# A change to a kernel

A Trainium2 kernel in raw Bass. Each change is traced through the code before it is run; then its result is given, and at the end why.

## The inputs

From the reference program:

~~~python
kernel_name = 'mk_recurrent_d1_jaxref_r4_9e49bf'
~~~

The reference program's inputs, by name, type and shape:

~~~text
L0_attn_hidden_states: float32 [4, 512, 512]
L0_attn_slope_rate: float32 [16, 1, 1]
L0_attn_w_qkv: float32 [6144, 512]
L0_attn_w_gate: float32 [2048, 512]
L0_attn_w_out: float32 [512, 2048]
L0_attn_norm_w: float32 [2048]
L0_ffn_router_weight: float32 [64, 512]
L0_ffn_router_bias: float32 [64]
L0_ffn_expert_bias: float32 [64, 512]
~~~

## The kernel

This version passes the check below.

~~~python
from contextlib import ExitStack
import numpy as np
import concourse.bass as bass
from concourse import mybir
ALU = mybir.AluOpType
ACT = mybir.ActivationFunctionType
F32 = mybir.dt.float32
F32R = mybir.dt.float32r
AX = mybir.AxisListType.X
P = 128
B, N, H = 4, 512, 512
NH, HD = 16, 128
KT = H // P
PAIRS = NH // 2
E = 64
TOP = 8
NX = 6
TAKEN = -3e38
WARM = 3
LN_EPS = 1e-5
RMS_EPS = 1e-6
QK0, VV, QK1, GG, OO = range(5)
QK = (QK0, QK1)
C = 2 * P
PART = 33
ROW = P + 8 * PART
class Lane:
    def __init__(self, sem):
        self.sem, self.count, self.queue, self.known = sem, 0, [], {}
    def wait_list(self, after):
        need = {}
        for ev in after:
            lane, v, _ = ev
            if self.known.get(lane, 0) >= v:
                continue
            if any(o is not ev and o[2].get(lane, 0) >= v and (o[0], o[1]) != (lane, v) for o in after):
                continue
            need[lane] = max(need.get(lane, 0), v)
        for lane, v, known in after:
            for k, kv in known.items():
                if self.known.get(k, 0) < kv:
                    self.known[k] = kv
            if self.known.get(lane, 0) < v:
                self.known[lane] = v
        return [(lane.sem, v) for lane, v in need.items()]
    def do(self, make, *after, mark=True):
        self.queue.append((self.wait_list([a for a in after if a]), make, (self.sem, 1) if mark else None))
        if not mark:
            return None
        self.count += 1
        known = dict(self.known)
        known[self] = self.count
        return (self, self.count, known)
    def dma(self, port, out, in_, *after):
        def make(eng):
            return eng.dma_start(out, in_)
        self.queue.append((self.wait_list([a for a in after if a]), make, (port.sem, 16)))
        port.count += 16
        known = dict(self.known)
        known[port] = port.count
        return (port, port.count, known)
    def play(self, eng):
        for waits, make, inc in self.queue:
            for sem, v in waits:
                eng.wait_ge(sem, v)
            ins = make(eng)
            if inc:
                ins.then_inc(*inc)
class Port:
    def __init__(self, sem):
        self.sem, self.count = sem, 0
class Ring:
    def __init__(self, n):
        self.free = [(i, ()) for i in range(n)]
    def take(self):
        return self.free.pop(0)
    def give(self, i, *evs):
        self.free.append((i, evs))
def build(nc, x, w, slope, norm_w, rw, rb, eb, ident_in, steps_in, out):
    gscr = nc.dram_tensor("gscr", (B * N, H), F32, kind="Internal").ap()
    dscr = nc.dram_tensor("dscr", (NH, ROW), F32, kind="Internal").ap()
    dtab = nc.dram_tensor("dtab", (NH, P, N), F32, kind="Internal").ap()
    with ExitStack() as ctx:
        def sb(name, shape, dt=F32):
            return ctx.enter_context(nc.sbuf_tensor(name, shape, dt))
        def sem(name):
            return ctx.enter_context(nc.semaphore(name))
        xh, xl = sb("xh", [P, 3, KT, N], F32R), sb("xl", [P, 3, KT, N], F32R)
        wh, wl = sb("wh", [P, 5, 1024], F32R), sb("wl", [P, 5, 1024], F32R)
        vh, vl = sb("vh", [P, 4, 256], F32R), sb("vl", [P, 4, 256], F32R)
        qh, ql = sb("qh", [P, N], F32R), sb("ql", [P, N], F32R)
        kh, kl = sb("kh", [P, 2, P], F32R), sb("kl", [P, 2, P], F32R)
        ph, pl = sb("ph", [P, 2, C], F32R), sb("pl", [P, 2, C], F32R)
        dh, dl = sb("dh", [P, 2, C], F32R), sb("dl", [P, 2, C], F32R)
        kvh, kvl = sb("kvh", [P, P], F32R), sb("kvl", [P, P], F32R)
        zh, zl = sb("zh", [P, 2, N], F32R), sb("zl", [P, 2, N], F32R)
        rhl = sb("rhl", [P, KT, 2 * E], F32R)
        eh, el = sb("eh", [P, H], F32R), sb("el", [P, H], F32R)
        whl, wT = sb("whl", [P, 2 * E], F32R), sb("wT", [P, P], F32R)
        qf, kf, vf = sb("qf", [P, N]), sb("kf", [P, N]), sb("vf", [P, 4, 512])
        pf, kt = sb("pf", [P, 2, P]), sb("kt", [P, 2, 2, P])
        raw = sb("raw", [P, 2, 1024])
        T = sb("T", [P, 4, N])
        D = sb("D", [P, 2, 2, N])
        sg = sb("sg", [P, 2, N])
        yacc = sb("yacc", [P, 2, 4, H])
        ss = sb("ss", [P, 2, N])
        sq = sb("sq", [P, 2, N])
        xs = sb("xs", [P, NX, H])
        lg = sb("lg", [P, 4, E])
        ex = sb("ex", [P, 4, E])
        en = sb("en", [P, 4, E])
        rest = sb("rest", [P, E])
        wt = sb("wt", [P, E])
        ident = sb("ident", [P, P])
        ebase = sb("ebase", [P, PART])
        mhalf = sb("mhalf", [P, 4])
        ones = sb("ones", [P, 1])
        dexp = sb("dexp", [P, PART])
        dval = sb("dval", [P, PART])
        dzero = sb("dzero", [NH, P])
        sl = sb("sl", [P, 1])
        nw = sb("nw", [P, NH])
        rbias = sb("rbias", [P, 1])
        st = sb("st", [P, 4, 6])
        mv = sb("mv", [P, 16, 2])
        ve = sb("ve", [P, 16])
        rstd = sb("rstd", [P, 16])
        mx = sb("mx", [P, 4])
        top = sb("top", [P, TOP])
        es = sb("es", [P, 4])
        s8 = sb("s8", [P, 1])
        ra = sb("ra", [P, 16, 2])
        vo = sb("vo", [P, 2, 4])
        ro = sb("ro", [P, 2, 4])
        psR = ctx.enter_context(nc.psum_tensor("psR", [P, 4, 512], F32))
        psS = ctx.enter_context(nc.psum_tensor("psS", [P, 1536], F32))
        psO = ctx.enter_context(nc.psum_tensor("psO", [P, 512], F32))
        pe, act, dve, pool = (Lane(sem(n)) for n in ("pe_done", "act_done", "dve_done", "pool_done"))
        sp = Lane(None)
        xs_port = [Port(sem(f"xs{i}")) for i in range(NX)]
        raw_port = [Port(sem(f"raw{i}")) for i in range(2)]
        d_port = [Port(sem(f"d{i}")) for i in range(2)]
        y_port = [[Port(sem(f"y{i}_{t}")) for t in range(4)] for i in range(2)]
        dscr_port = Port(sem("dscr_w"))
        def once(name, dst, src, *after):
            return sp.dma(Port(sem(name)), dst, src, *after)
        ring = Ring(4)
        tring = Ring(4)
        xring = Ring(NX)
        rring = Ring(2)
        sqring = Ring(2)
        def f32(ap):
            return ap.bitcast(F32)
        def mm(o, l, r, start, stop):
            return lambda e: e.matmul(o, l, r, start=start, stop=stop)
        def group(o, ops, after, then={}):
            for i, (l, r) in enumerate(ops):
                ev = pe.do(mm(o, l, r, i == 0, i == len(ops) - 1), *(after if i == 0 else ()), *then.get(i, ()),
                           mark=i == len(ops) - 1)
            return ev
        ln_ev = {}
        def load_x(tt):
            i, free = xring.take()
            return i, sp.dma(xs_port[i], xs[:, i, :], x[tt * P:(tt + 1) * P, :], *free)
        def moments(tt, i, ld):
            return dve.do(lambda v: v.bn_stats(st[:, tt % 4, :], xs[:, i, :]), ld)
        def spread(tt, e):
            e = dve.do(lambda v: v.bn_aggr(mv[:, tt, :], st[:, tt % 4, :]), e)
            e = dve.do(lambda v: v.tensor_scalar(ve[:, tt:tt + 1], mv[:, tt, 1:2], LN_EPS, None, ALU.add), e)
            ln_ev[tt] = pool.do(lambda g: g.tensor_tensor(rstd[:, tt:tt + 1], ve[:, tt:tt + 1], mhalf[:, 0:1],
                                                          ALU.pow), e, mhalf_ev)
        def stat(tt, i, ld):
            spread(tt, moments(tt, i, ld))
        def normalise(tt, i, ld):
            return dve.do(lambda v: v.tensor_scalar(xs[:, i, :], xs[:, i, :], mv[:, tt, 0:1], rstd[:, tt:tt + 1],
                                                    ALU.subtract, ALU.mult), ld, ln_ev[tt])
        x_ready, x_hi, x_used = {}, {}, {}
        def turn(i, nx, in_psO=False):
            bank, free = (None, o_free[0]) if in_psO else ring.take()
            dst = psO if in_psO else psR[:, bank, :]
            for k in range(KT):
                ev = pe.do(lambda e, k=k: e.transpose(dst[:, k * P:(k + 1) * P], xs[:, i, k * P:(k + 1) * P],
                                                      ident[:, :]), *((nx, ident_ev) + free if k == 0 else ()),
                           mark=k == KT - 1)
            xring.give(i, ev)
            return bank, ev
        def place(tt, bank, ev, slot, prev_use=None):
            t = tt % 4
            src = (psO[:, :] if bank is None else psR[:, bank, :]).rearrange("p (k t) -> p k t", k=KT)
            dh, dl = xh[:, slot, :, t * P:(t + 1) * P], xl[:, slot, :, t * P:(t + 1) * P]
            hi = act.do(lambda a: a.activation(dh, src, ACT.Copy), ev, prev_use)
            lo = dve.do(lambda v: v.tensor_sub(dl, src, f32(dh)), hi)
            if bank is None:
                o_free[0] = (lo,)
            else:
                ring.give(bank, lo)
            x_ready[slot] = x_ready[(slot, t)] = lo
            x_hi[(slot, t)] = hi
        def xpose(tt, i, nx, slot, prev_use=None):
            place(tt, *turn(i, nx), slot, prev_use)
        seq = list(range(PAIRS)) + list(range(PAIRS - 2, -1, -1))
        to_load = [(0, p) for p in (VV, QK0, GG, QK1, OO)]
        to_load += [(wi, p) for wi in range(1, len(seq)) for p in (VV, QK0, GG, QK1, OO)]
        w_ready, w_hi, w_used, loaded = {}, {}, {}, {}
        def load_piece():
            if to_load:
                wi, piece = to_load.pop(0)
                i, free = rring.take()
                loaded[(wi, piece)] = i, sp.dma(raw_port[i], raw[:, i, :], w[seq[wi], piece], *free)
        def split_half(wi, piece, c):
            i, ld = loaded[(wi, piece)]
            cs = slice(c * 512, c * 512 + 512)
            w_hi[(piece, c)] = hi = act.do(lambda e: e.activation(wh[:, piece, cs], raw[:, i, cs], ACT.Copy),
                                           ld, w_used.get(piece))
            w_ready[(piece, c)] = lo = dve.do(
                lambda e: e.tensor_sub(wl[:, piece, cs], raw[:, i, cs], f32(wh[:, piece, cs])), hi)
            if c == 1:
                rring.give(i, lo)
                load_piece()
        def split_piece(wi, piece):
            split_half(wi, piece, 0)
            split_half(wi, piece, 1)
        d_ready, d_used = {}, {}
        dtab_ev = {}
        def spread_decay(p0, p1):
            n = 2 * (p1 - p0)
            port = Port(sem(f"dtab{p0}"))
            for o, (off, step) in enumerate(((P, -1), (P + 1, 0))):
                src = bass.AP(tensor=dscr.tensor, offset=2 * p0 * ROW + off, ap=[[ROW, n], [step, P], [1, C]])
                ev = sp.dma(port, dtab[2 * p0:2 * p1, :, o * C:o * C + C], src, *dscr_ev)
            for p in range(p0, p1):
                dtab_ev[p] = ev
        def load_decay(wi):
            p = seq[wi]
            d_ready[wi] = sp.dma(d_port[wi % 2], D[:, wi % 2, :, :],
                                 dtab[2 * p:2 * p + 2].rearrange("h j t -> j h t"), *d_used.get(wi - 2, ()), dtab_ev[p])
        def project(slot, piece, off):
            bank, free = ring.take()
            ws = [slice(off + k * P, off + (k + 1) * P) for k in range(KT)]
            ops = [(wh[:, piece, ws[k]], xh[:, slot, k, :]) for k in range(KT)]
            ops += [(wh[:, piece, ws[k]], xl[:, slot, k, :]) for k in range(KT)]
            ops += [(wl[:, piece, ws[k]], xh[:, slot, k, :]) for k in range(KT)]
            ev = group(psR[:, bank, :], ops, (x_ready[slot], w_ready[(piece, off // 512)]) + free)
            w_used[piece] = x_used[slot] = ev
            return bank, ev
        owed = []
        def settle():
            while owed:
                owed.pop(0)()
        def silu(bank, ev, dst, src, hi_ap, lo_ap, done):
            t, free = tring.take()
            e = act.do(lambda a: a.activation(T[:, t, :], psR[:, bank, :], ACT.Sigmoid), ev, *free)
            e = dve.do(lambda v: v.tensor_mul(dst, psR[:, bank, :], T[:, t, :]), e)
            ring.give(bank, e)
            tring.give(t, e)
            if done == "q":
                ready["qf"] = e
            settle()
            def split():
                hi = act.do(lambda a: a.activation(hi_ap, src, ACT.Copy), e)
                ready[done] = dve.do(lambda v: v.tensor_sub(lo_ap, src, f32(hi_ap)), hi)
            owed.append(split)
        ready = {}
        def vslot(s, t):
            return s % 2 * 2 + (t >= 2)
        def values(s, t0, slot):
            bank, free = ring.take()
            for j in range(2):
                tk = slice((t0 + j) * P, (t0 + j + 1) * P)
                wv = [slice(k * 256, k * 256 + 256) for k in range(KT)]
                ops = [(xh[:, slot, k, tk], wh[:, VV, wv[k]]) for k in range(KT)]
                ops += [(xh[:, slot, k, tk], wl[:, VV, wv[k]]) for k in range(KT)]
                ops += [(xl[:, slot, k, tk], wh[:, VV, wv[k]]) for k in range(KT)]
                if s == 0 and t0 == j == 0:
                    then = {0: (x_hi[(slot, 0)], w_hi[(VV, 0)]), 2: (w_hi[(VV, 1)],),
                            4: (w_ready[(VV, 1)],), 8: (x_ready[(slot, 0)],)}
                else:
                    then = {0: (x_ready[(slot, t0 + j)], w_ready[(VV, 1)])}
                ev = group(psR[:, bank, j * 256:j * 256 + 256], ops, free if j == 0 else (), then)
            w_used[VV] = x_used[slot] = ev
            i = vslot(s, t0)
            silu(bank, ev, vf[:, i, :], vf[:, i, 0:256], vh[:, i, :], vl[:, i, :], ("v", s, t0 // 2))
        s_free, kt_free, kv_free = [()], [()], [()]
        def scores(u, done):
            for t in range(2):
                turned = pe.do(lambda e, t=t: e.transpose(psS[:, 1024 + t * P:1024 + t * P + P], kf[:, t * P:t * P + P],
                                                          ident[:, :]),
                               *((ready["k"], *kt_free[0]) if t == 0 else ()), mark=t == 1)
            for c in range(2):
                ts = slice(c * C + P, c * C + C)
                last = group(psS[:, 512 + c * P:512 + c * P + P], [(kf[:, ts], qf[:, ts])],
                             (ready["qf"], *s_free[0], *kv_free[0]) if c == 0 else ())
            if u > 0:
                last = state(u - 1, p_ready[u - 1])
            for c in range(2):
                qs = slice(c * C, c * C + C)
                ops = [(kh[:, c, :], qh[:, qs]), (kh[:, c, :], ql[:, qs]), (kl[:, c, :], qh[:, qs])]
                wide = group(psS[:, qs], ops, (done,) if c == 0 else ())
            return wide, last, turned
        def decayed(u, evs, wi, hh):
            wide, last, turned = evs
            tab, ready_d = D[:, wi % 2, hh, :], d_ready[wi]
            for k in range(2):
                end = C - 1 - k * P
                key = act.do(lambda a, k=k, end=end: a.activation(kt[:, u % 2, k, :],
                                                                  psS[:, 1024 + k * P:1024 + k * P + P],
                                                                  ACT.Copy, scale=tab[:, end:end + 1]), turned, ready_d)
            kt_free[0] = (key,)
            t, free = tring.take()
            src = psS[:, 0:512].rearrange("p (c t) -> p c t", c=2)
            dst = T[:, t, :].rearrange("p (c t) -> p c t", c=2)
            e = dve.do(lambda v: v.tensor_mul(dst, src, tab[:, 0:C].unsqueeze(1).to_broadcast([P, 2, C])),
                       wide, ready_d, *free)
            settle()
            hi = act.do(lambda a: a.activation(ph[:, :, :], dst, ACT.Copy), e)
            src_f = psS[:, 512:768].rearrange("p (c t) -> p c t", c=2)
            f = dve.do(lambda v: v.tensor_mul(pf[:, :, :], src_f, tab[:, 0:P].unsqueeze(1).to_broadcast([P, 2, P])),
                       last, *kv_free[0])
            s_free[0] = (f,)
            lo = dve.do(lambda v: v.tensor_sub(pl[:, :, :], dst, f32(ph[:, :, :])), hi)
            tring.give(t, lo)
            t2, free = tring.take()
            q = dve.do(lambda v: v.tensor_mul(T[:, t2, 0:C], qf[:, C:], tab[:, C:2 * C]), *free)
            d_used[wi] = key, q
            hi = act.do(lambda a: a.activation(dh[:, u % 2, :], T[:, t2, 0:C], ACT.Copy), q)
            q = dve.do(lambda v: v.tensor_sub(dl[:, u % 2, :], T[:, t2, 0:C], f32(dh[:, u % 2, :])), hi)
            tring.give(t2, q)
            return {"wide": lo, "last": f, "key": key, "query": q}
        def state(u, done):
            s, hh = divmod(u, 2)
            o = psS[:, 768:896]
            ops = [(kt[:, u % 2, k, :], vf[:, vslot(s, 0), k * 256 + hh * P:k * 256 + hh * P + P]) for k in range(2)]
            ev = group(o, ops, (done["key"], ready[("v", s, 0)]))
            hi = act.do(lambda a: a.activation(kvh[:, :], o, ACT.Copy), ev)
            done["state"] = lo = dve.do(lambda v: v.tensor_sub(kvl[:, :], o, f32(kvh[:, :])), hi)
            kv_free[0] = (lo,)
            return ev
        o_free, sg_free, ss_ev = [()], {}, {}
        def mix_chunks(s, hh, done):
            hs = slice(hh * P, hh * P + P)
            for c in range(2):
                i, qs = vslot(s, 2 * c), slice(c * C, c * C + C)
                ops = [(vh[:, i, hs], ph[:, c, :]), (vl[:, i, hs], ph[:, c, :]), (vh[:, i, hs], pl[:, c, :])]
                for j, (l, r) in enumerate(ops):
                    pe.do(mm(psO[:, qs], l, r, c == 0 and j == 0, False),
                          *((done["wide"], ready[("v", s, c)]) if j == 0 else ()),
                          *(o_free[0] if c == 0 and j == 0 else ()), mark=False)
            for c in range(2):
                i = vslot(s, 2 * c)
                ev = pe.do(mm(psO[:, c * C + P:c * C + C], vf[:, i, 256 + hh * P:256 + hh * P + P], pf[:, c, :],
                              False, False), done["last"], mark=c == 1)
            return ev
        def mix_state(u, done):
            d = u % 2
            ops = [(kvh[:, :], dh[:, d, :]), (kvl[:, :], dh[:, d, :]), (kvh[:, :], dl[:, d, :])]
            for j, (l, r) in enumerate(ops):
                ev = pe.do(mm(psO[:, C:], l, r, False, j == 2), *((done["state"], done["query"]) if j == 0 else ()),
                           mark=j == 2)
            return ev
        def gated(u, s, hh, head, ev, sig, first):
            t, free = tring.take()
            z = dve.do(lambda v: v.scalar_tensor_tensor(T[:, t, :], psO[:, :], nw[:, head:head + 1],
                                                        sg[:, u % 2, :], ALU.mult, ALU.mult),
                       ev, sig, nw_ev, *free)
            sg_free[u] = z
            def split():
                hi = act.do(lambda a: a.activation(zh[:, hh, :], T[:, t, :], ACT.Copy), z)
                ready["z"] = lo = dve.do(lambda v: v.tensor_sub(zl[:, hh, :], T[:, t, :], f32(zh[:, hh, :])), hi)
                tring.give(t, lo)
            settle()
            if u == 2 * S - 1:
                split()
            else:
                owed.append(split)
            j, qfree = sqring.take()
            q = act.do(lambda a: a.activation(sq[:, j, :], psO[:, :], ACT.Square), z, *qfree)
            o_free[0] = (z, q)
            y = s % 2
            if first:
                a = pool.do(lambda g: g.tensor_copy(ss[:, y, :], sq[:, j, :]), q, ss_ev.get(y))
            else:
                lane = dve if u == 2 * S - 1 else pool
                a = lane.do(lambda g: g.tensor_add(ss[:, y, :], ss[:, y, :], sq[:, j, :]), q, ss_ev.get(y))
            ss_ev[y] = a
            sqring.give(j, a)
        def gate(u, slot, hh):
            bank, ev = project(slot, GG, hh * 512)
            e = act.do(lambda a: a.activation(sg[:, u % 2, :], psR[:, bank, :], ACT.Sigmoid), ev, sg_free.get(u - 2))
            ring.give(bank, e)
            return e
        y_ev = {}
        def rms(y):
            for t in range(4):
                ev = pe.do(mm(psO[:, t:t + 1], ss[:, y, t * P:(t + 1) * P], ones[:, :], True, True),
                           *((ss_ev[y], ones_ev) + o_free[0] if t == 0 else ()), mark=t == 3)
            ss_ev[y] = ev
            e = dve.do(lambda v: v.tensor_scalar(vo[:, y, :], psO[:, 0:4], 1.0 / (NH * HD), RMS_EPS,
                                                 ALU.mult, ALU.add), ev)
            o_free[0] = (e,)
            rms_ev[y] = pool.do(lambda g: g.tensor_tensor(ro[:, y, :], vo[:, y, :], mhalf[:, :], ALU.pow),
                                e, mhalf_ev)
        rms_ev, held = {}, {}
        def out_tile(bank, t, heads, after):
            tk = slice(t * P, (t + 1) * P)
            for hh in heads:
                wo = slice(hh * 512, hh * 512 + 512)
                ops = [(zh[:, hh, tk], wh[:, OO, wo]), (zh[:, hh, tk], wl[:, OO, wo]), (zl[:, hh, tk], wh[:, OO, wo])]
                for j, (l, r) in enumerate(ops):
                    ev = pe.do(mm(psR[:, bank, :], l, r, hh == 0 and j == 0, hh == 1 and j == 2),
                               *(after if hh == heads[0] and j == 0 else ()), mark=j == 2)
            w_used[OO] = ev
            return ev
        def add_tile(y, t, bank, ev, first):
            acc = yacc[:, y, t, :]
            if first:
                e = dve.do(lambda v: v.tensor_copy(acc, psR[:, bank, :]), ev, y_ev.get((y, t)))
            else:
                e = dve.do(lambda v: v.tensor_add(acc, psR[:, bank, :], acc), ev, y_ev.get((y, t)))
            ring.give(bank, e)
            y_ev[(y, t)] = e
        def project_out(y, first):
            for t in range(4):
                bank, free = ring.take()
                ev = out_tile(bank, t, (0, 1), (ready["z"], w_ready[(OO, 1)]) + free)
                add_tile(y, t, bank, ev, first)
        def fetch(tt, where=xs):
            rows = slice(tt * P, (tt + 1) * P)
            if where is D:
                i, used = len(seq) % 2, d_used[len(seq) - 2]
                sp.dma(d_port[i], D[:, i, 0, :], x[rows, :], *used)
                ld = sp.dma(d_port[i], D[:, i, 1, :], gscr[rows, :], g_ev[tt], *used)
                held[tt] = D[:, i, 0, :], D[:, i, 1, :], (ld,), lambda e: None
            elif where is raw:
                i, free = rring.take()
                ld = sp.dma(raw_port[i], raw[:, i, 0:512], x[rows, :], *free)
                ld = sp.dma(raw_port[i], raw[:, i, 512:1024], gscr[rows, :], g_ev[tt], *free)
                held[tt] = raw[:, i, 0:512], raw[:, i, 512:1024], (ld,), lambda e: rring.give(i, e)
            else:
                i, ldx = load_x(tt)
                j, free = xring.take()
                ldg = sp.dma(xs_port[j], xs[:, j, :], gscr[rows, :], g_ev[tt], *free)
                def give(e):
                    xring.give(i, e)
                    xring.give(j, e)
                held[tt] = xs[:, i, :], xs[:, j, :], (ldx, ldg), give
        def finish_tile(y, tt, on_pool=False):
            t = tt % 4
            acc = yacc[:, y, t, :]
            xt, gt, landed, give = held.pop(tt)
            if on_pool:
                e = act.do(lambda a: a.activation(acc, acc, ACT.Copy, scale=ro[:, y, t:t + 1]), y_ev[(y, t)], rms_ev[y])
                e = pool.do(lambda g: g.tensor_mul(acc, acc, gt), e, *landed)
                e = pool.do(lambda g: g.tensor_add(acc, acc, xt), e)
            else:
                e = dve.do(lambda v: v.scalar_tensor_tensor(acc, acc, ro[:, y, t:t + 1], gt, ALU.mult, ALU.mult),
                           y_ev[(y, t)], rms_ev[y], *landed)
                e = dve.do(lambda v: v.tensor_add(acc, acc, xt), e)
            give(e)
            y_ev[(y, t)] = sp.dma(y_port[y][t], out[tt * P:(tt + 1) * P, :], acc, e)
        def scale_tile(y, tt, bank, ev, add):
            acc = yacc[:, y, tt % 4, :]
            xt, gt, landed, give = held[tt]
            if add:
                add_tile(y, tt % 4, bank, ev, False)
                y_ev[(y, tt % 4)] = dve.do(lambda v: v.tensor_mul(acc, acc, gt), y_ev[(y, tt % 4)], *landed)
                return
            e = dve.do(lambda v: v.tensor_mul(acc, psR[:, bank, :], gt), ev, *landed)
            ring.give(bank, e)
            y_ev[(y, tt % 4)] = e
        def finish_scaled_tile(y, tt, on_pool):
            t = tt % 4
            acc = yacc[:, y, t, :]
            xt, gt, landed, give = held.pop(tt)
            if on_pool:
                e = act.do(lambda a: a.activation(acc, acc, ACT.Copy, scale=ro[:, y, t:t + 1]), y_ev[(y, t)], rms_ev[y])
                e = pool.do(lambda g: g.tensor_add(acc, acc, xt), e)
            else:
                e = dve.do(lambda v: v.scalar_tensor_tensor(acc, acc, ro[:, y, t:t + 1], xt, ALU.mult, ALU.add),
                           y_ev[(y, t)], rms_ev[y])
            y_ev[(y, t)] = sp.dma(y_port[y][t], out[tt * P:(tt + 1) * P, :], acc, e)
        lg_ev, ex_ev, g_ev, rt = {}, {}, {}, {}
        def router_logits(b, slot):
            bank, free = ring.take()
            ops = [(rhl[:, k, :], xh[:, slot, k, :]) for k in range(KT)]
            ops += [(rhl[:, k, :], xl[:, slot, k, :]) for k in range(KT)]
            ev = group(psR[:, bank, :], ops, (x_ready[slot], r_ready) + free)
            x_used[slot] = ev
            t, tfree = xring.take()
            e = act.do(lambda a: a.activation(xs[:, t, :], psR[:, bank, :], ACT.Identity, bias=rbias[:, :]),
                       ev, rbias_ev, *tfree)
            ring.give(bank, e)
            rt["logits"] = t, e
        def router_shift(b):
            t, e = rt["logits"]
            bank2, free = ring.take()
            for k in range(4):
                ev = pe.do(lambda p, k=k: p.transpose(psR[:, bank2, k * P:(k + 1) * P], xs[:, t, k * P:(k + 1) * P],
                                                      ident[:, :]), *((e,) + free if k == 0 else ()), mark=k == 3)
            xring.give(t, ev)
            src = psR[:, bank2, :].rearrange("p (t e) -> p t e", t=4)
            e = act.do(lambda a: a.activation(en[:, :, :], src[:, :, E:2 * E], ACT.Copy), ev, rt.get("en_free"))
            e = dve.do(lambda v: v.tensor_add(lg[:, :, :], src[:, :, 0:E], en[:, :, :]), e, rt.get("top_done"))
            ring.give(bank2, e)
            e = dve.do(lambda v: v.tensor_reduce(mx[:, :], lg[:, :, :], AX, ALU.max), e, rt.get("mx"))
            for k in range(4):
                e2 = dve.do(lambda v, k=k: v.tensor_scalar(lg[:, k, :], lg[:, k, :], mx[:, k:k + 1], None,
                                                           ALU.subtract), e)
            rt["mx"] = e2
            lg_ev[b] = e2
        def router_exp(b):
            prev = rt.get("top_done")
            e1 = act.do(lambda a: a.activation(ex[:, :, :], lg[:, :, :], ACT.Sigmoid), lg_ev[b], prev)
            e2 = act.do(lambda a: a.activation(en[:, :, :], lg[:, :, :], ACT.Sigmoid, scale=-1.0), lg_ev[b], prev)
            e = dve.do(lambda v: v.reciprocal(en[:, :, :], en[:, :, :]), e2)
            ex_ev[b] = rt["en_free"] = e = dve.do(lambda v: v.tensor_mul(ex[:, :, :], ex[:, :, :], en[:, :, :]), e, e1)
            e = dve.do(lambda v: v.tensor_reduce(es[:, :], ex[:, :, :], AX, ALU.add), e, prev)
            rt["sums"] = dve.do(lambda v: v.reciprocal(ra[:, 4 * b:4 * b + 4, 1], es[:, :]), e)
        def router_top(tt):
            b, k = divmod(tt, 4)
            prev = rt.get("top_done")
            e = dve.do(lambda v: v.max(top[:, :], lg[:, k, :]), ex_ev[b], prev)
            e = dve.do(lambda v: v.match_replace(rest[:, :], top[:, :], lg[:, k, :], TAKEN), e)
            wv = dve.do(lambda v: v.scalar_tensor_tensor(wt[:, :], rest[:, :], TAKEN / 2, ex[:, k, :],
                                                         ALU.is_lt, ALU.mult), e)
            hi = act.do(lambda a: a.activation(whl[:, 0:E], wt[:, :], ACT.Copy), wv, rt.get("whl_free"))
            e = dve.do(lambda v: v.tensor_reduce(s8[:, :], wt[:, :], AX, ALU.add), wv)
            e = dve.do(lambda v: v.tensor_mul(ra[:, tt, 0:1], s8[:, :], ra[:, tt, 1:2]), e, rt["sums"])
            lo = dve.do(lambda v: v.tensor_sub(whl[:, E:2 * E], wt[:, :], f32(whl[:, 0:E])), hi)
            rt["top_done"] = rt["whl"] = lo
        def router_turn(tt):
            bank, free = ring.take()
            ev = pe.do(lambda p: p.transpose(psR[:, bank, 0:P], f32(whl[:, :]), ident[:, :]), rt["whl"], *free)
            rt["whl_free"] = ev
            e = act.do(lambda a: a.activation(wT[:, :], psR[:, bank, 0:P], ACT.Copy), ev, rt.get("wT_free"))
            ring.give(bank, e)
            rt["wT"] = e
        def router_out(tt, i, ld):
            bank, free = ring.take()
            ev = group(psR[:, bank, :], [(wT[:, :], eh[:, :]), (wT[:, :], el[:, :])], (rt["wT"], e_ready) + free)
            rt["wT_free"] = ev
            nx = normalise(tt, i, ld)
            t, tfree = tring.take()
            e = dve.do(lambda v: v.tensor_scalar(T[:, t, :], xs[:, i, :], ra[:, tt, 0:1], None, ALU.mult), nx, *tfree)
            e = dve.do(lambda v: v.scalar_tensor_tensor(T[:, t, :], psR[:, bank, :], ra[:, tt, 1:2], T[:, t, :],
                                                        ALU.mult, ALU.add), e, ev)
            ring.give(bank, e)
            sg_e = act.do(lambda a: a.activation(xs[:, i, :], T[:, t, :], ACT.Sigmoid), e)
            e = dve.do(lambda v: v.tensor_mul(xs[:, i, :], xs[:, i, :], T[:, t, :]), sg_e)
            tring.give(t, e)
            g_ev[tt] = sp.dma(xs_port[i], gscr[tt * P:(tt + 1) * P, :], xs[:, i, :], e)
            xring.give(i, g_ev[tt])
        mhalf_ev = pool.do(lambda g: g.memset(mhalf[:, :], -0.5))
        ebase_ev = pool.do(lambda g: g.memset(ebase[:, :], float(np.e)))
        ones_ev = pool.do(lambda g: g.memset(ones[:, :], 1.0))
        rzero_ev = pool.do(lambda g: g.memset(rbias[:, :], 0.0))
        z_ev = pool.do(lambda g: g.memset(dzero[:, :], 0.0))
        act.do(lambda a: a.activation(es[:, 0:1], ones[:, :], ACT.Sigmoid), ones_ev)
        first_x = [load_x(t) for t in range(4)]
        ident_ev = once("ident_in", ident[:, :], ident_in)
        load_piece()
        sl_ev = once("slope_in", sl[:, :], bass.AP(tensor=slope.tensor, offset=0, ap=[[1, NH], [0, 8], [1, 1]]))
        dexp_ev = once("steps_in", dexp[:, :], steps_in)
        load_piece()
        nw_ev = once("nw_in", nw[:, :], norm_w)
        rbias_ev = once("rb_in", rbias[0:E, :], rb, rzero_ev)
        second_x = [load_x(4 + t) for t in range(2)]
        idle, _ = tring.take()
        e = dve.do(lambda v: v.memset(T[:, idle, :], 0.0))
        for i in range(WARM):
            ev = pe.do(mm(psS[:, 0:512], T[:, idle, 0:P], T[:, idle, :], True, True), e)
        tring.give(idle, ev)
        m = [moments(t, *first_x[t]) for t in range(2)]
        normal, turned = [], []
        for t in range(4):
            spread(t, m[t])
            if t < 2:
                m.append(moments(t + 2, *first_x[t + 2]))
            if t > 0:
                normal.append(normalise(t - 1, *first_x[t - 1]))
                turned.append(turn(first_x[t - 1][0], normal[t - 1]))
        normal.append(normalise(3, *first_x[3]))
        turned.append(turn(first_x[3][0], normal[3], True))
        split_half(0, VV, 0)
        second_x += [load_x(6 + t) for t in range(2)]
        split_half(0, VV, 1)
        place(0, *turned[0], 0)
        place(1, *turned[1], 0)
        place(2, *turned[2], 0)
        place(3, *turned[3], 0)
        split_piece(0, QK0)
        e = pool.do(lambda g: g.tensor_scalar(dexp[:, :], dexp[:, :], sl[:, :], None, ALU.mult), sl_ev, dexp_ev)
        dval_ev = pool.do(lambda g: g.tensor_tensor(dval[:, :], ebase[:, :], dexp[:, :], ALU.pow), e, ebase_ev)
        dscr_ev = (
            sp.dma(dscr_port, bass.AP(tensor=dscr.tensor, offset=0, ap=[[ROW, NH], [1, P]]), dzero[:, :], z_ev),
            sp.dma(dscr_port, bass.AP(tensor=dscr.tensor, offset=P, ap=[[ROW, NH], [PART, 8], [1, PART]]), dval[:, :],
                   dval_ev),
        )
        spread_decay(0, 1)
        load_decay(0)
        for t in range(2):
            stat(4 + t, *second_x[t])
        split_piece(0, GG)
        order = [(p, b) for p in range(PAIRS) for b in (0, 1)]
        order += [(p, b) for p in range(PAIRS - 1, -1, -1) for b in (2, 3)]
        S = len(order)
        wi_of = [s // 2 if s < 16 else (s - 2) // 2 for s in range(S)]
        xslot = {0: 0, 1: 1, 2: 2, 3: 0}
        pend = {}
        def later(u, fn):
            pend.setdefault(u, []).append(fn)
        def prep_tile(tt, u, slot):
            later(u - 2.5, lambda: held.__setitem__(tt, load_x(tt)))
            later(u - 2, lambda: stat(tt, *held[tt]))
            later(u - 1, lambda: held.__setitem__(tt, (held[tt][0], normalise(tt, *held[tt]))))
            later(u, lambda: xpose(tt, *held[tt], slot, x_used.get(slot)))
        def router(b, u):
            slot = xslot[b]
            later(u, lambda: router_logits(b, slot))
            later(u + 1, lambda: router_shift(b))
            later(u + 2, lambda: router_exp(b))
            for t in range(4):
                tt, v = b * 4 + t, u + 3 + 2 * t
                later(v, lambda tt=tt: router_top(tt))
                later(v + 0.5, lambda tt=tt: held.__setitem__(tt, load_x(tt)))
                later(v + 1.2, lambda tt=tt: router_turn(tt))
                later(v + 1, lambda tt=tt: router_out(tt, *held[tt]))
        router(0, 4)
        router(1, 14)
        for t in range(4):
            prep_tile(8 + t, 19 + 2 * t, 2)
            prep_tile(12 + t, (30, 30, 31, 32)[t], 0)
        def finish(u, tt, after, where=xs):
            later(u + 0.5, lambda: fetch(tt, where))
            if after:
                later(after, lambda: finish_tile(tt // 4 % 2, tt))
        for t in range(4):
            finish(30 + t // 2, t, 31 + t // 2)
            finish(32 + t // 2, 4 + t, 33 + t // 2)
            finish(61, 8 + t, (63, 63, None, None)[t], raw if t == 3 else xs)
            finish((61, 61, 62.5, 62.5)[t], 12 + t, None, (raw, D, xs, xs)[t])
        router(2, 34)
        router(3, 44)
        def load_router():
            i, free = xring.take()
            held["r"] = i, sp.dma(xs_port[i], xs[:, i, 0:KT * E], rw, *free)
            j, free = xring.take()
            ld = sp.dma(xs_port[j], xs[0:E, j, :], eb, *free)
            held["e"] = j, sp.dma(xs_port[j], xs[E:P, j, :], eb, ld)
        def split_router():
            nonlocal r_ready, e_ready
            i, ld = held.pop("r")
            src = xs[:, i, 0:KT * E].rearrange("p (k e) -> p k e", k=KT)
            hi = act.do(lambda a: a.activation(rhl[:, :, 0:E], src, ACT.Copy), ld)
            r_ready = dve.do(lambda v: v.tensor_sub(rhl[:, :, E:2 * E], src, f32(rhl[:, :, 0:E])), hi)
            xring.give(i, r_ready)
            j, ld = held.pop("e")
            hi = act.do(lambda a: a.activation(eh[:, :], xs[:, j, :], ACT.Copy), ld)
            e_ready = dve.do(lambda v: v.tensor_sub(el[:, :], xs[:, j, :], f32(eh[:, :])), hi)
            xring.give(j, e_ready)
        r_ready = e_ready = None
        later(1.5, load_router)
        later(3, split_router)
        def hook(u):
            for fn in pend.pop(u, ()):
                fn()
        p_ready = {}
        sig = {}
        def finish_head(u):
            s, hh = divmod(u, 2)
            p, b = order[s]
            ev = mix_state(u, p_ready[u])
            gated(u, s, hh, 2 * p + hh, ev, sig[u], p == (0 if s < 16 else PAIRS - 1) and hh == 0)
        for s in range(S):
            p, b = order[s]
            slot, wi = xslot[b], wi_of[s]
            new_pair = s > 0 and wi_of[s - 1] != wi
            last_of_pair = s + 1 < S and wi_of[s + 1] != wi
            for hh in range(2):
                u = 2 * s + hh
                hook(u - 0.1)
                if u == 0:
                    values(0, 0, slot)
                    values(0, 2, slot)
                bank, ev = project(slot, QK[hh], 0)
                first_keys = kf.rearrange("p (c t) -> p c t", c=2)[:, :, 0:P]
                silu(bank, ev, kf[:, :], first_keys, kh[:, :, :], kl[:, :, :], "k")
                if u == 0:
                    stat(6, *second_x[2])
                bank, ev = project(slot, QK[hh], 512)
                silu(bank, ev, qf[:, :], qf[:, :], qh[:, :], ql[:, :], "q")
                if u == 1:
                    sig[u] = gate(u, slot, hh)
                    for t in range(2):
                        xpose(4 + t, second_x[t][0], normal[t], 1)
                if u == 1:
                    for t in range(2, 4):
                        xpose(4 + t, second_x[t][0], normal[t], 1)
                if hh == 1 and s > 0:
                    first, last = (0, PAIRS - 1) if s - 1 < 16 else (PAIRS - 1, 0)
                    project_out((s - 1) % 2, order[s - 1][0] == first)
                    if order[s - 1][0] == last:
                        rms((s - 1) % 2)
                if new_pair and hh == 0:
                    split_piece(wi, GG)
                if last_of_pair and hh == 1:
                    split_piece(wi + 1, QK0)
                hook(u + 0.2)
                if s == 0 and hh == 0:
                    settle()
                    sig[u] = gate(u, slot, hh)
                    stat(7, *second_x[3])
                    split_piece(0, QK1)
                elif hh == 0:
                    values(s, 2, slot)
                elif s + 1 < S:
                    values(s + 1, 0, xslot[order[s + 1][1]])
                if u > 0:
                    mix_chunks(*divmod(u - 1, 2), p_ready[u - 1])
                if u == 2 * S - 1:
                    settle()
                evs = scores(u, ready["q"])
                if u == 0:
                    normal = [normalise(4 + t, *second_x[t]) for t in range(4)]
                p_ready[u] = decayed(u, evs, wi, hh)
                if 1 < u < 2 * S - 1:
                    sig[u] = gate(u, slot, hh)
                if new_pair:
                    split_piece(wi, (QK1, OO)[hh])
                if u > 0:
                    finish_head(u - 1)
                    if hh == 0:
                        settle()
                if u == 2 * S - 1:
                    sig[u] = gate(u, slot, hh)
                if s == 0 and hh == 1:
                    split_piece(0, OO)
                if s == 0 and hh == 0:
                    spread_decay(1, PAIRS)
                if s == 0 and hh == 0 or new_pair and hh == 1:
                    if wi + 1 < len(seq):
                        load_decay(wi + 1)
                if last_of_pair and hh == 0:
                    split_piece(wi + 1, VV)
                hook(u)
                hook(u + 0.5)
        y, b = (S - 1) % 2, order[S - 1][1]
        settle()
        tiles = [ring.take() for t in range(4)]
        for t, (bank, free) in enumerate(tiles):
            out_tile(bank, t, (0,), (ready["z"], w_ready[(OO, 1)]) + free)
            if t == 1:
                state(2 * S - 1, p_ready[2 * S - 1])
                finish_tile((S - 2) % 2, order[S - 2][1] * 4 + 2)
                finish_tile((S - 2) % 2, order[S - 2][1] * 4 + 3, True)
        mix_chunks(S - 1, 1, p_ready[2 * S - 1])
        finish_head(2 * S - 1)
        for t, (bank, _) in enumerate(tiles):
            if t > 0:
                pe.do(mm(psR[:, bank, :], ident[:, :], yacc[:, y, t, :], False, False), y_ev[(y, t)], mark=False)
        for t, (bank, _) in enumerate(tiles):
            ev = out_tile(bank, t, (1,), (ready["z"],))
            scale_tile(y, b * 4 + t, bank, ev, t == 0)
            if t == 0:
                rms(y)
        for t in (1, 0, 2, 3):
            finish_scaled_tile(y, b * 4 + t, t == 0)
        assert not pend
        ends = [y_ev[(y, t)] for y in range(2) for t in range(4)]
        with nc.Block() as block:
            @block.tensor
            def _(e):
                pe.play(e)
            @block.scalar
            def _(e):
                act.play(e)
            @block.vector
            def _(e):
                dve.play(e)
            @block.gpsimd
            def _(e):
                pool.play(e)
            @block.sync
            def _(e):
                sp.play(e)
                for port in xs_port + [dscr_port]:
                    e.wait_ge(port.sem, port.count)
                for lane, v, _ in ends:
                    e.wait_ge(lane.sem, v)
def kernel(L0_attn_hidden_states, L0_attn_slope_rate, L0_attn_w_qkv, L0_attn_w_gate, L0_attn_w_out, L0_attn_norm_w,
           L0_ffn_router_weight, L0_ffn_router_bias, L0_ffn_expert_bias):
    import concourse.bacc as _bacc
    from concourse.bass_utils import run_bass_kernel_spmd as _run
    def as_np(a):
        return np.ascontiguousarray(np.asarray(a))
    wq = as_np(L0_attn_w_qkv).reshape(PAIRS, 2, 3, HD, KT, P)
    wg = as_np(L0_attn_w_gate).reshape(PAIRS, 2, HD, KT, P)
    wo = as_np(L0_attn_w_out).reshape(H, PAIRS, 2, HD)
    w = np.empty((PAIRS, 5, P, 1024), wq.dtype)
    for i, piece in enumerate(QK):
        w[:, piece, :, 0:512] = wq[:, i, 1].transpose(0, 3, 2, 1).reshape(PAIRS, P, 512)
        w[:, piece, :, 512:1024] = wq[:, i, 0].transpose(0, 3, 2, 1).reshape(PAIRS, P, 512)
    w[:, VV] = wq[:, :, 2].transpose(0, 4, 3, 1, 2).reshape(PAIRS, P, 1024)
    w[:, GG] = wg.transpose(0, 4, 1, 3, 2).reshape(PAIRS, P, 1024)
    w[:, OO] = wo.transpose(1, 3, 2, 0).reshape(PAIRS, P, 1024)
    arrays = {
        "x": as_np(L0_attn_hidden_states).reshape(B * N, H),
        "w": w,
        "slope": as_np(L0_attn_slope_rate).reshape(NH, 1),
        "norm_w": np.ascontiguousarray(as_np(L0_attn_norm_w).reshape(NH, HD).T),
        "rw": np.ascontiguousarray(as_np(L0_ffn_router_weight).reshape(E, KT, P).transpose(2, 1, 0)).reshape(P, KT * E),
        "rb": as_np(L0_ffn_router_bias).reshape(E, 1),
        "eb": as_np(L0_ffn_expert_bias),
        "ident_in": np.eye(P, dtype=np.float32),
        "steps_in": -np.tile(np.arange(8 * PART, dtype=np.float32).reshape(8, PART), (NH, 1)),
    }
    nc = _bacc.Bacc("TRN2", target_bir_lowering=False, num_devices=1, dynamic_dma_scratch_size=4096)
    args = {n: nc.dram_tensor(n, a.shape, mybir.dt.from_np(a.dtype), kind="ExternalInput").ap()
            for n, a in arrays.items()}
    out = nc.dram_tensor("out_0_dram", (B * N, H), F32, kind="ExternalOutput").ap()
    build(nc, **args, out=out)
    r = _run(nc, [arrays], core_ids=[0])
    return r.results[0]["out_0_dram"].reshape(B, N, H)
~~~

## The check

Each version is built for the chip and then run in the instruction-level simulator with its race detector on. The run must end, and the outputs must be finite and agree with the reference within bounds. A version can fail by a data race, a semaphore race, a deadlock, NaN or inf, wrong values, a read of memory that it has not written, or a refusal by the build. The simulator fills memory that was never written with NaN and refuses most reads of bytes that still belong to an earlier tile. The race detector takes semaphore waits and drains, with what follows from them, as order. Queue order serves between TensorE's matmuls and transposes, except in the row-tile case below; on another engine it does not order a compute instruction's write after an earlier compute instruction's read, whatever the distance. It also counts as data races, when nothing orders them, two engines on one PSUM bank and 32-partition quadrant, reads included; two matmuls from different row tiles of one tiling mode into one bank and quadrant; and two Pool instructions in which different Q7 cores both read or both write the same 16 partitions, the cores being counted from each operand's start partition. A wait on an engine's compute instruction covers its earlier compute instructions. Most reads of SBUF or PSUM bytes last written under another tensor's name are refused, padding included.

## Change 1, to the kernel above

~~~diff
--- before.py
+++ after.py
@@ -327,11 +327,11 @@
             q = dve.do(lambda v: v.tensor_sub(dl[:, u % 2, :], T[:, t2, 0:C], f32(dh[:, u % 2, :])), hi)
             tring.give(t2, q)
             return {"wide": lo, "last": f, "key": key, "query": q}
-        def state(u, done):
+        def state(u, done, *after):
             s, hh = divmod(u, 2)
             o = psS[:, 768:896]
             ops = [(kt[:, u % 2, k, :], vf[:, vslot(s, 0), k * 256 + hh * P:k * 256 + hh * P + P]) for k in range(2)]
-            ev = group(o, ops, (done["key"], ready[("v", s, 0)]))
+            ev = group(o, ops, (done["key"], ready[("v", s, 0)]) + after)
             hi = act.do(lambda a: a.activation(kvh[:, :], o, ACT.Copy), ev)
             done["state"] = lo = dve.do(lambda v: v.tensor_sub(kvl[:, :], o, f32(kvh[:, :])), hi)
             kv_free[0] = (lo,)
@@ -696,11 +696,6 @@
                 if u == 1:
                     for t in range(2, 4):
                         xpose(4 + t, second_x[t][0], normal[t], 1)
-                if hh == 1 and s > 0:
-                    first, last = (0, PAIRS - 1) if s - 1 < 16 else (PAIRS - 1, 0)
-                    project_out((s - 1) % 2, order[s - 1][0] == first)
-                    if order[s - 1][0] == last:
-                        rms((s - 1) % 2)
                 if new_pair and hh == 0:
                     split_piece(wi, GG)
                 if last_of_pair and hh == 1:
@@ -712,9 +707,16 @@
                     stat(7, *second_x[3])
                     split_piece(0, QK1)
                 elif hh == 0:
+                    settle()
                     values(s, 2, slot)
                 elif s + 1 < S:
+                    settle()
                     values(s + 1, 0, xslot[order[s + 1][1]])
+                if hh == 1 and s > 0:
+                    first, last = (0, PAIRS - 1) if s - 1 < 16 else (PAIRS - 1, 0)
+                    project_out((s - 1) % 2, order[s - 1][0] == first)
+                    if order[s - 1][0] == last:
+                        rms((s - 1) % 2)
                 if u > 0:
                     mix_chunks(*divmod(u - 1, 2), p_ready[u - 1])
                 if u == 2 * S - 1:
@@ -722,11 +724,13 @@
                 evs = scores(u, ready["q"])
                 if u == 0:
                     normal = [normalise(4 + t, *second_x[t]) for t in range(4)]
+                if new_pair and hh == 0:
+                    split_piece(wi, QK1)
                 p_ready[u] = decayed(u, evs, wi, hh)
                 if 1 < u < 2 * S - 1:
                     sig[u] = gate(u, slot, hh)
-                if new_pair:
-                    split_piece(wi, (QK1, OO)[hh])
+                if new_pair and hh == 1:
+                    split_piece(wi, OO)
                 if u > 0:
                     finish_head(u - 1)
                     if hh == 0:
@@ -746,15 +750,15 @@
                 hook(u + 0.5)
         y, b = (S - 1) % 2, order[S - 1][1]
         settle()
+        state(2 * S - 1, p_ready[2 * S - 1], *s_free[0])
+        mix_chunks(S - 1, 1, p_ready[2 * S - 1])
         tiles = [ring.take() for t in range(4)]
         for t, (bank, free) in enumerate(tiles):
             out_tile(bank, t, (0,), (ready["z"], w_ready[(OO, 1)]) + free)
             if t == 1:
-                state(2 * S - 1, p_ready[2 * S - 1])
+                finish_head(2 * S - 1)
                 finish_tile((S - 2) % 2, order[S - 2][1] * 4 + 2)
                 finish_tile((S - 2) % 2, order[S - 2][1] * 4 + 3, True)
-        mix_chunks(S - 1, 1, p_ready[2 * S - 1])
-        finish_head(2 * S - 1)
         for t, (bank, _) in enumerate(tiles):
             if t > 0:
                 pe.do(mm(psR[:, bank, :], ident[:, :], yacc[:, y, t, :], False, False), y_ev[(y, t)], mark=False)
~~~

### Trace

1. The hunks, in order.
   - `state(u, done, *after)`: extra waits for the group writing `psS[:, 768:896]` (second bank of `psS`).
   - The `project_out`/`rms` block is deleted from its early place.
   - `settle()` is added before `values(s, 2, ...)` and `values(s + 1, 0, ...)`. The block returns after `values` and before `mix_chunks`. It touches psR banks, `yacc`, `zh`/`zl`, `wh`/`wl[OO]`, `psO`, `ss`, `vo`, `ro`.
   - The QK1 split moves from after `gate` to between `scores` and `decayed`; the OO split stays on `hh == 1`. It touches `raw` slots, `raw_port` and `wh`/`wl[QK1]`.
   - Tail: `state(2S-1, ..., *s_free[0])` and `mix_chunks` come before the four `ring.take()`; `finish_head(2S-1)` moves into the `t == 1` trip.

2. Can the new queue orders deadlock? Every wait passed to `do` or `dma` is an event object returned by an earlier call. Emission order is therefore a valid order for all queues together. The only emission failures would be an empty ring or a missing key, checked below.

3. Does every key exist when read? At u = 2s, `ready["q"]` used to be set by the `settle()` inside the `silu` of `values`. Now the added `settle()` sets it, before `evs = scores(u, ready["q"])`. The v split owed by `values` is emitted by the `settle()` in `decayed(u)`.
   - For `mix_chunks` at u = 2s+1, `("v", s, 1)` was emitted in `decayed(2s)` and `("v", s, 0)` in `decayed(2s-1)`.
   - At u = 1 the keys ("v",0,0) and ("v",0,1) come from u = 0.
   - At u = 63 there is no `values`; `if u == 2 * S - 1: settle()` sets q.

4. Does the later `project_out` still see the right `zh`? At u = 2s, `finish_head(2s-1)` is followed by `if hh == 0: settle()`, so both halves for s-1 are split before u = 2s+1. `ready["z"]` is the DVE event of the later half, and a wait on it covers the earlier half. The next writer of `zh[:, 0]` is `finish_head(2s)`, still after the block; its ACT write waits `z`, which waits a later PE event, so the reads by `out_tile` are over. The OO weights are rewritten at `hh == 1` after the block, with `w_used[OO]` as a wait.

5. Does `rms` still fit in `psO`? It waits `o_free[0]`, sets `o_free[0] = (e,)`, and `mix_chunks` of the same u waits that on its first matmul. At u = 31, `rms(0)` precedes `hook(31)`, where `finish_tile(0, 0)` reads `rms_ev[0]`. At u = 33, `rms(1)` precedes `hook(33)`. `ss[:, 0]` is next overwritten in `finish_head(32)` at u = 33, and `ss_ev[0]` is the PE event of `rms` at u = 31. At u = 63, `rms(0)` precedes the tail's `finish_tile`. All close.

6. Does the earlier q split overwrite `qh`/`ql` under a reader? The ACT copy waits `e`, the DVE multiply, which waits the q projection on PE, emitted after `scores(u-1)` had read `qh`. The wide scores group waits only `done`; its bank `psS[:, 0:512]` was last read on DVE in `decayed(u-1)`. The q split's `tensor_sub` is emitted after that, so waiting on it covers the read. The split moved ahead of `values`, but not ahead of `decayed(u-1)`.

7. `values(s + 1, 0)` writes `vf`/`vh` slot `(s+1) % 2 * 2`, last read by PE in `state(2s-1)` inside `scores(2s)` and in `mix_chunks` at u = 2s. The DVE write waits the PE event of the new group, so those are over. DVE's own earlier read of `vf` in the split was waited on by PE in `mix_chunks`, so the chain also orders that same-engine write after the read. The delay of `project_out` has no bearing here.

8. The QK1 split moved ahead of `decayed`. `wh[:, QK1]` was last read in the projections of u-1 (odd); `w_used[QK1]` holds that event. The next reader is u+1. Load order: `to_load` is VV, QK0, GG, QK1, OO, and splits run VV, QK0 (last of pair), GG, QK1 (u even), OO (u odd); each split's end loads the piece two ahead, so `loaded[(wi, QK1)]` exists. The slot's next DMA waits `lo`. The split uses no PSUM and no `T` slot.

9. PSUM ring. `values` returns its bank inside `silu`; `project_out` takes and returns one per trip. `router_turn` at `hook(u + 0.2)` now precedes `project_out`, and also returns its bank. Each taker waits the giver's event, so order in the list is immaterial.

10. Tail: does `state(63)` collide with a reader of the second `psS` bank? `decayed(63)` reads `psS[:, 512:768]` on DVE as `f`, and `s_free[0] = (f,)`. The new call passes `*s_free[0]`, which arrives as a tuple and is joined by `+ after`. The earlier ACT and DVE reads of 768:896 by `state(62)` are also covered, since `f` waited `*kv_free[0]`, whose `lo` waited `hi`. The Trainium skill's PSUM page says two engines on one bank and quadrant collide even at disjoint columns, so this wait is the needed one.

11. `kvh` is rewritten by that call. Its reader `mix_state(62)` was in `finish_head(62)` at u = 63, earlier on PE; the ACT write waits the newer group event. `kvl` waits `hi`. Closed.

12. `mix_chunks(S-1, 1)` now runs before the tiles. Its first matmul waits `o_free[0]`, the `(z, q)` of head 62, set in `finish_head(62)`. It opens `psO` with `start`; until `mix_state(63)` only psR banks are written, so nothing clears those bits. `psR` tiles lie in other banks.

13. `finish_head(63)` inside the `t == 1` trip: `done["state"]` exists from step 10, and `sig[63]` was set after `finish_head(62)`. In `gated`, `u == 2 * S - 1` splits at once and changes `ready["z"]`. So trips t = 2 and 3 of `out_tile(bank, t, (0,), ...)` wait for the head-63 split. Is that a cycle? `z` needs `mix_state(63)`, which stands on PE before trip 2, so no. The split writes `zh[:, 1]` while tiles read `zh[:, 0]`. The old `zh[:, 1]` readers, `project_out(S-2)`, are earlier on PE than `mix_state(63)`.

14. Resources of that head: all `T` slots are given back after the `settle()` that follows the loop, so `tring.take()` succeeds; `sqring` gives after each use. `sg[:, 1]` is its own gate. The `ss` add on DVE waits the ACT square and the earlier Pool event through `ss_ev`.

15. `finish_tile` for tiles 10 and 11 now follows `finish_head`. Both were fetched at `hook(61.5)`; `y_ev` and `rms_ev[0]` are from u = 63. The identity matmuls accumulate after all four head-0 groups have started their banks, as `start` requires. Head-1 tiles wait `ready["z"]`. `rms(y)` for t = 0 waits `ss_ev[y]` and the new `o_free[0]`, hence after both reads of `psO`.

16. Weighing. No missing key, empty ring, lost wait or reordered overwrite was found; arithmetic and operands are unchanged. The riskiest new access is `state(63)` writing the `psS` bank that `f` reads, and `*s_free[0]` passed to `group(o, ops, ... + after)` closes it. The second risk, the changed `ready["z"]` inside the tile loop, only delays. The forecast is a pass.

Verdict before the run: it passes the check (chance of passing: 94 in 100).

### Result

The version passed the check.

## Why change 1 passed

A near version failed with a data race:

~~~text
PsumBankConflict: PSUM bank conflict (core 0): PE WRITE(psS) and the earlier DVE READ(psS) both use PSUM bank 5, partitions 0-31, and nothing orders them: the earlier instruction is DVE instruction #1464 and engine PE is only synchronized with DVE instructions through #1462.
Prior Instruction I-11629 : DVE TensorTensor wait:S[dve_done]>=1462 out=[dt.float32@pf_set:[[256, 128], [1, 256]]] in=[dt.float32@psS_set+512:[[1536, 128], [1, 256]], dt.float32@D_set+512:[[2048, 128], [0, 2], [1, 128]]] op=AluOpType.mult  update:S[dve_done]++1
[cut]
~~~

From that version to this one:

~~~diff
--- before.py
+++ after.py
@@ -328,9 +328,9 @@
             tring.give(t2, q)
             return {"wide": lo, "last": f, "key": key, "query": q}
-        def state(u, done):
+        def state(u, done, *after):
             s, hh = divmod(u, 2)
             o = psS[:, 768:896]
             ops = [(kt[:, u % 2, k, :], vf[:, vslot(s, 0), k * 256 + hh * P:k * 256 + hh * P + P]) for k in range(2)]
-            ev = group(o, ops, (done["key"], ready[("v", s, 0)]))
+            ev = group(o, ops, (done["key"], ready[("v", s, 0)]) + after)
             hi = act.do(lambda a: a.activation(kvh[:, :], o, ACT.Copy), ev)
             done["state"] = lo = dve.do(lambda v: v.tensor_sub(kvl[:, :], o, f32(kvh[:, :])), hi)
@@ -697,9 +697,4 @@
                     for t in range(2, 4):
                         xpose(4 + t, second_x[t][0], normal[t], 1)
-                if hh == 1 and s > 0:
-                    first, last = (0, PAIRS - 1) if s - 1 < 16 else (PAIRS - 1, 0)
-                    project_out((s - 1) % 2, order[s - 1][0] == first)
-                    if order[s - 1][0] == last:
-                        rms((s - 1) % 2)
                 if new_pair and hh == 0:
                     split_piece(wi, GG)
@@ -713,7 +708,14 @@
                     split_piece(0, QK1)
                 elif hh == 0:
+                    settle()
                     values(s, 2, slot)
                 elif s + 1 < S:
+                    settle()
                     values(s + 1, 0, xslot[order[s + 1][1]])
+                if hh == 1 and s > 0:
+                    first, last = (0, PAIRS - 1) if s - 1 < 16 else (PAIRS - 1, 0)
+                    project_out((s - 1) % 2, order[s - 1][0] == first)
+                    if order[s - 1][0] == last:
+                        rms((s - 1) % 2)
                 if u > 0:
                     mix_chunks(*divmod(u - 1, 2), p_ready[u - 1])
@@ -749,5 +751,5 @@
         y, b = (S - 1) % 2, order[S - 1][1]
         settle()
-        state(2 * S - 1, p_ready[2 * S - 1])
+        state(2 * S - 1, p_ready[2 * S - 1], *s_free[0])
         mix_chunks(S - 1, 1, p_ready[2 * S - 1])
         tiles = [ring.take() for t in range(4)]
~~~

The easiest place to break was the tail. `state(2 * S - 1, ...)` now runs straight after the `settle()` that follows the loop and writes `psS[:, 768:896]`. That is the bank from which `decayed(63)` reads `psS[:, 512:768]` on DVE. The group's own waits are `done["key"]`, an ACT event, and an older value split; neither follows that read. `*s_free[0]` adds the event `f` of the read itself.

The near version moved the call the same way without that argument. Its message names the pair: a PE write of `psS` against DVE instruction #1464, a multiply from `psS_set+512` into `pf_set`, with PE synchronized only through #1462.

In the kernel before the change, `state` stood after `out_tile` calls whose wait on `ready["z"]`, a DVE event queued after `f`, covered the read.

The deciding rule is in the message and the Trainium skill's PSUM page: two engines on one bank and quadrant need an order even at disjoint columns. The moved `project_out` also stands in both versions' difference; the message does not blame it.

On a chip. No chip run of this version is shown, and a pass in the simulator leaves that open.

The trace in hindsight. Step 10 decided it: it named the reader `f`, the shared bank at columns 512:768 and 768:896, and the wait `*s_free[0]`, which is the pair in the near version's message. One sentence of step 9 is false: `router_turn` falls only on even u (8.2, 10.2 and so on), where no `project_out` runs, so the move did not change their order; the step's conclusion about the ring stands. Recounted: `rms` falls at u = 31, 33 and 63 in the loop and once more in the tail, `finish_tile` handles tiles 10 and 11 in the tail, and `kv_free[0]` is indeed a wait of `f`. The result settles, for the simulator, the doubts over the delayed `project_out`, the earlier QK1 split and the changed `ready["z"]` inside the tile loop. No step rested on left-out lines.

To carry over. When a matmul group is moved ahead of work whose waits happened to cover another engine's read of the same PSUM bank, check that a wait at the group or earlier on TensorE still covers that read, even at disjoint columns.
